# A change to a kernel

A Trainium2 kernel in raw Bass. Each change is traced through the code before it is run; then its result is given, and at the end why.

## The inputs

From the reference program:

~~~python
kernel_name = 'mk_hybrid_d1_jaxref_r4_cbfbf7'
_drawn_inputs = setup_inputs
def setup_inputs(seed: int=0):
    np.random.seed(seed)
    _w = jnp.asarray
    def _L0_attn_a_setup():
        import jax, jax.numpy as jnp
        import numpy as np
        D_MODEL = 256
        N_HEAD = 16
        SEQ = 512
        BATCH = 2
        key = jax.random.key(seed)
        x = jax.random.normal(key, (BATCH, SEQ, D_MODEL), dtype=jnp.float32)
        return {'x': x}
    _L0_attn_a_in = _L0_attn_a_setup()
    def _L0_attn_b_setup():
        import jax, jax.numpy as jnp
        import numpy as np
        B, S, D = (4, 512, 256)
        GAMMA = 1.0
        key = jax.random.key(seed)
        ks = jax.random.split(key, 9)
        scale = 1.0 / np.sqrt(D)
        return {'x': jax.random.normal(ks[0], (B, S, D), dtype=jnp.float32), 'Wq': jax.random.normal(ks[1], (D, D), dtype=jnp.float32) * scale, 'bq': jax.random.normal(ks[2], (D,), dtype=jnp.float32) * 0.01, 'Wk': jax.random.normal(ks[3], (D, D), dtype=jnp.float32) * scale, 'bk': jax.random.normal(ks[4], (D,), dtype=jnp.float32) * 0.01, 'Wv': jax.random.normal(ks[5], (D, D), dtype=jnp.float32) * scale, 'bv': jax.random.normal(ks[6], (D,), dtype=jnp.float32) * 0.01, 'Wo': jax.random.normal(ks[7], (D, D), dtype=jnp.float32) * scale, 'bo': jax.random.normal(ks[8], (D,), dtype=jnp.float32) * 0.01}
    _L0_attn_b_in = _L0_attn_b_setup()
    def _L0_ffn_setup():
        import jax, jax.numpy as jnp
        import numpy as np
        B, T, D, F_FF, E, K = (8, 512, 256, 1024, 8, 2)
        key = jax.random.key(seed)
        ks = jax.random.split(key, 6)
        s = 1.0 / np.sqrt(D)
        return {'x': jax.random.normal(ks[0], (B, T, D), jnp.float32), 'Wr': jax.random.normal(ks[1], (D, E), jnp.float32) * s, 'W1': jax.random.normal(ks[2], (E, D, F_FF), jnp.float32) * s, 'b1': jax.random.normal(ks[3], (E, F_FF), jnp.float32) * 0.01, 'W2': jax.random.normal(ks[4], (E, F_FF, D), jnp.float32) * (1.0 / np.sqrt(F_FF)), 'b2': jax.random.normal(ks[5], (E, D), jnp.float32) * 0.01}
    _L0_ffn_in = _L0_ffn_setup()
    _d = {'L0_attn_a_x': _L0_attn_a_in['x'], 'L0_attn_b_Wq': _L0_attn_b_in['Wq'], 'L0_attn_b_bq': _L0_attn_b_in['bq'], 'L0_attn_b_Wk': _L0_attn_b_in['Wk'], 'L0_attn_b_bk': _L0_attn_b_in['bk'], 'L0_attn_b_Wv': _L0_attn_b_in['Wv'], 'L0_attn_b_bv': _L0_attn_b_in['bv'], 'L0_attn_b_Wo': _L0_attn_b_in['Wo'], 'L0_attn_b_bo': _L0_attn_b_in['bo'], 'L0_ffn_Wr': _L0_ffn_in['Wr'], 'L0_ffn_W1': _L0_ffn_in['W1'], 'L0_ffn_b1': _L0_ffn_in['b1'], 'L0_ffn_W2': _L0_ffn_in['W2'], 'L0_ffn_b2': _L0_ffn_in['b2']}
    _x0 = _d['L0_attn_a_x']
    _d['L0_attn_a_x'] = jax.random.normal(jax.random.fold_in(jax.random.key(seed), 1), (2, 2048, 256), dtype=_x0.dtype)
    del _x0
    return _d
def setup_inputs(seed=0):
    import zlib
    import numpy as np
    out = dict(_drawn_inputs(seed))
    spreads = {}
    factors = {'L0_attn_b_bv': 7.633, 'L0_attn_b_bo': 8.0, 'L0_ffn_b1': 8.0, 'L0_ffn_b2': 6.736}
    for name, (base, spread) in spreads.items():
        noise = np.random.default_rng([zlib.crc32(name.encode()), seed]).standard_normal(out[name].shape)
        drawn = base * np.exp(spread * noise) if base else spread * noise
        out[name] = jnp.asarray(drawn.astype(out[name].dtype))
    for name, factor in factors.items():
        out[name] = (out[name] * factor).astype(out[name].dtype)
    return out
~~~

## The kernel

This version passes the check below. Parts that the changes do not touch are left out, as marked.

~~~python
from contextlib import ExitStack
import numpy as np
import concourse.bass as bass
from concourse import mybir
F32 = mybir.dt.float32
F32R = mybir.dt.float32r
F16 = mybir.dt.float16
U32 = mybir.dt.uint32
I32 = mybir.dt.int32
ALU = mybir.AluOpType
ACT = mybir.ActivationFunctionType
AX = mybir.AxisListType
P = 128
EPS = 1e-5
NB, S, D = 2, 2048, 256
TILES = S // P
CHUNK = 512
CHUNKS = S // CHUNK
TPC = CHUNK // P
KD = D // P
HEADS, HD = 16, 16
PAIRS = HEADS // 2
GROUPS = HEADS // 4
# ... lines 24 to 26 left out
class Program:
    def __init__(self, nc, ctx, args):
        self.nc, self.stage_sems = nc, []
        self.s_out = nc.alloc_semaphore(name="out_stored")
        self.s_x = [[nc.alloc_semaphore(name=f"x_loaded{b}_{c}") for c in range(CHUNKS)] for b in range(NB)]
# ... lines 32 to 36 left out
        sb = self.sb(ctx)
        self.x = sb("x", [P, NB * TILES, D], F32)
        self.ident = sb("ident", [P, P], F32)
        self.ident16 = sb("ident16", [P, P], F16)
        self.ones = sb("ones", [P, P], F32)
# ... lines 42 to 57 left out
    def sb(self, ctx):
        return lambda name, shape, dt: ctx.enter_context(self.nc.sbuf_tensor(name, shape, dt))
    def ps(self, ctx):
        return lambda name, shape, dt: ctx.enter_context(self.nc.psum_tensor(name, shape, dt))
    def sems(self, stage, *names):
        made = [self.nc.alloc_semaphore(name=f"{stage}_{n}") for n in names]
        self.stage_sems += made
        return made
# ... lines 66 to 69 left out
class DistanceInputs:
    def __init__(self, pr, ctx):
        sb = pr.sb(ctx)
        self.pr = pr
# ... lines 74 to 79 left out
    def load(self, sp):
        pr = self.pr
        for n, w in (("v", pr.Wv), ("o", pr.Wo), ("q", pr.Wq), ("k", pr.Wk)):
            sp.dma_start(self.raw[n], w.rearrange("(k p) n -> p k n", p=P)).then_inc(pr.s_dw, 16)
        for i, v in enumerate((pr.bq, pr.bk, pr.bv)):
            sp.dma_start(self.bias_rows[KD * i:KD * i + KD, :], v.rearrange("(k p) -> k p", p=P)).then_inc(pr.s_db, 16)
        sp.dma_start(self.bo_row, pr.bo.rearrange("(o d) -> o d", o=1)).then_inc(pr.s_db, 16)
class Norm:
    CHAIN = 11
    def __init__(self, pr, st, b):
        self.pr, self.b, self.parts = pr, b, 0
        self.s_stats, self.s_aggr, self.s_chain = pr.sems(st, f"stats{b}", f"aggr{b}", f"newton{b}")
    def stats(self, dve, t):
        dve.bn_stats(self.pr.stats[:, t, :], self.pr.x[:, self.b * TILES + t, :]).then_inc(self.s_stats, 1)
    def guess(self, dve, first=0, end=TILES):
        pr, b, self.cut = self.pr, self.b, slice(first, end)
# ... lines 96 to 101 left out
        v, y = pr.vare[:, self.cut], pr.rstd[:, b, self.cut]
        dve.tensor_scalar(v, pr.mv[:, b, self.cut, 1], EPS, None, ALU.add).then_inc(self.s_chain, 1)
# ... lines 104 to 106 left out
    def newton(self, dve, i):
        pr, done = self.pr, self.done + 3 * i
        v, y, a, c = pr.vare[:, self.cut], pr.rstd[:, self.b, self.cut], pr.newton[:, 0, self.cut], pr.newton[:, 1, self.cut]
# ... lines 110 to 125 left out
class Routing:
    def __init__(self, pr, st, b, bank):
        self.pr, self.b, self.bank = pr, b, bank
        (self.s_shift, self.s_shifts, self.s_gathered, self.s_sum, self.s_pooled, self.s_logit, self.s_logits, self.s_best,
         self.s_chosen) = pr.sems(st, f"shift{b}", f"shifts{b}", f"gathered{b}", f"sum{b}", f"pooled{b}", f"logit{b}",
                                  f"logits{b}", f"best{b}", f"chosen{b}")
    def shift(self, dve):
        pr, b = self.pr, self.b
# ... lines 134 to 138 left out
        pr, b = self.pr, self.b
# ... lines 140 to 147 left out
    def sums(self, pe):
        pe.wait_ge(self.s_gathered, TILES)
        for k in range(KD):
            mm = pe.matmul(self.bank[:, k:k + 1], self.pr.gathered[:, k * P:(k + 1) * P], self.pr.ones[:, 0:1], start=True, stop=True)
        mm.then_inc(self.s_sum, 1)
    def mean(self, dve):
        dve.wait_ge(self.s_sum, 1)
        dve.tensor_scalar(self.pr.pooled[:], self.bank[:, 0:KD], 1.0 / S, None, ALU.mult).then_inc(self.s_pooled, 1)
    def products(self, pe):
        pe.wait_ge(self.s_pooled, 1)
        pe.wait_ge(self.pr.s_wr, 16)
        for k in range(KD):
            mm = pe.matmul(self.bank[0:1, 0:E], self.pr.pooled[:, k:k + 1], self.pr.wr[:, k, :], start=(k == 0), stop=(k == KD - 1))
        mm.then_inc(self.s_logit, 1)
    def choose(self, dve):
        pr, b = self.pr, self.b
        dve.wait_ge(self.s_logit, 1)
        dve.tensor_copy(pr.logits[:], self.bank[0:1, 0:E]).then_inc(self.s_logits, 1)
# ... lines 166 to 169 left out
        dve.tensor_tensor(pr.lead[0:1, b:b + 1], pr.best[0:1, 0:1], pr.best[0:1, 1:2], ALU.subtract).then_inc(self.s_chosen, 1)
def load_batch(pr, sp, b):
    for c in range(CHUNKS):
        sp.dma_start(pr.x[:, b * TILES + c * TPC:b * TILES + (c + 1) * TPC, :],
                     pr.x_d[b, c * CHUNK:(c + 1) * CHUNK, :].rearrange("(t p) d -> p t d", p=P)).then_inc(pr.s_x[b][c], 16)
def setup(pr):
    nc = pr.nc
    s_zero, s_made = pr.sems("setup", "zero", "made")
    with ExitStack() as ctx:
        block = ctx.enter_context(nc.Block())
        @block.sync
        def _(sp):
            load_batch(pr, sp, 0)
        @block.gpsimd
        def _(pool):
            pool.memset(pr.ident[:], 0.0).then_inc(s_zero, 1)
            pool.memset(pr.ident16[:], 0.0).then_inc(s_zero, 1)
            pool.memset(pr.ones[:], 1.0).then_inc(s_made, 1)
            pool.wait_ge(s_zero, 2)
            for m in (pr.ident, pr.ident16):
                pool.affine_select(out=m[:], in_=m[:], compare_op=ALU.not_equal, fill=1.0, base=0,
                                   pattern=[[-1, P]], channel_multiplier=1).then_inc(s_made, 1)
def head_attention(pr, distance_inputs):
    nc, x = pr.nc, pr.x
    GH = 4
    GD = GH * HD
    NG = NB * GROUPS
    with ExitStack() as ctx:
        sb, ps = pr.sb(ctx), pr.ps(ctx)
        values = sb("a_values", [P, 2, TILES, GH, 32], F32)
# ... lines 200 to 206 stand in the diff
        rden = sb("a_rden", [P, TPC, GH], F32)
        onorm = sb("a_onorm", [P, TPC, GH, HD], F32)
        scores = ps("a_scores", [P, 2 * SR, CHUNK], F32)
        spare = ps("a_out", [P, 2, CHUNK], F32)
        first_norm = Norm(pr, "a", 0)
# ... lines 212 to 220 stand in the diff
                  "first": [(0, 0, CHUNK, (0, 1), (0, 0))],
                  "pair": [(1, P, 3 * P, (0, 1), (0, 0)), (3, 3 * P, P, (0, 1), (3 * P, 3 * P))],
# ... lines 223 to 228 stand in the diff
            steps += [(G, c, kind, TPC * c) for kind in ("first", "pair", "last")]
            output_end.append(len(steps))
        GS = len(steps) // NG
        units = [(n, i) for n, (G, c, kind, kt) in enumerate(steps) for i in range(UNITS[kind])]
        first_unit = [units.index((n, 0)) for n in range(len(steps))] + [len(units)]
        masks_by, masks = [], 0
        for G, c, kind, kt in steps:
            masks += UNITS[kind] * len(TRIANGLES.get(kind, ()))
            masks_by.append(masks)
        done = CHUNKS * GROUPS
        STATS_AT = {done + 1: range(TILES // 2), done + 3: range(TILES // 2, TILES)}
# ... lines 240 to 257 stand in the diff
                    dve.wait_ge(pr.s_x[0][c], 16)
                    for t in range(TPC * c, TPC * (c + 1)):
                        first_norm.stats(dve, t)
                def split(job):
                    G, cc = divmod(job, CHUNKS)
                    b, g = divmod(G, GROUPS)
                    if cc == 0 and G >= 2:
                        dve.wait_ge(s_pv, output_end[CHUNKS * (G - 1) - 1])
                    for t in range(TPC * cc, TPC * (cc + 1)):
                        dve.tensor_scalar(values[:, G % 2, t, :, 0:HD],
                                          x[:, b * TILES + t, GD * g:GD * (g + 1)].rearrange("p (h e) -> p h e", h=GH),
# ... lines 269 to 304 stand in the diff
                place(1)
                split(2)
                split(3)
                for i, (G, c) in enumerate(outputs):
                    b, g = divmod(G, GROUPS)
                    if G + 1 < NG and c >= 2:
                        jobs = [CHUNKS * (G + 1) + 2 * (c - 2) + i for i in range(2)]
                        for job in jobs:
                            split(job)
                        for job in jobs:
                            place(job)
                    if i == 1:
                        place(2)
                        place(3)
                    if i == CHUNKS + 1:
                        for s_chunk in pr.s_x[1]:
                            dve.wait_ge(s_chunk, 16)
                        second_norm.whole(dve)
                    if i in STATS_AT:
                        dve.wait_ge(s_added, CHUNKS * GROUPS)
                        for t in STATS_AT[i]:
                            next_norm.stats(dve, t)
# ... lines 327 to 331 left out
                    dve.wait_ge(s_pv, output_end[i])
                    dve.tensor_copy(osb[:, i % 2, :], spare[:, i % 2, :]).then_inc(s_ocopy, 1)
                    dve.wait_ge(s_oturn, i + 1)
                    o = spare[:, i % 2, :].rearrange("p (t j e) -> p t j e", t=TPC, j=GH)
                    dve.reciprocal(rden[:], o[:, :, :, HD]).then_inc(s_rden, 1)
                    dve.wait_ge(s_rden, i + 1)
                    dve.tensor_tensor(onorm[:], o[:, :, :, 0:HD], rden[:].unsqueeze(3).to_broadcast([P, TPC, GH, HD]),
                                      ALU.mult).then_inc(s_onorm, 1)
                    dve.wait_ge(s_onorm, i + 1)
                    xv = x[:, b * TILES + c * TPC:b * TILES + (c + 1) * TPC, GD * g:GD * (g + 1)]\
                        .rearrange("p t (j e) -> p t j e", j=GH)
                    dve.tensor_tensor(xv, xv, onorm[:], ALU.add).then_inc(s_added, 1)
                    if i == MEAN_AT:
                        routing.mean(dve)
                    if i == CHOOSE_AT:
                        routing.choose(dve)
            @block.scalar
            def _(act):
                for u in range(len(units)):
                    act.wait_ge(s_scores, u + 1)
                    if u >= UR:
                        act.wait_ge(s_pv, units[u - UR][0] + 1)
                    act.activation(probs[:, u % UR], scores[:, 2 * (u % SR):2 * (u % SR) + 2, :], ACT.Exp, scale=HD ** -0.5)\
# ... lines 355 to 374 stand in the diff
                            blocks = probs[:, u % UR].rearrange("p h (q n) -> p (h q) n", n=P)
                            for first, apart in TRIANGLES[kind]:
# ... lines 377 to 384 stand in the diff
                routed = []
# ... lines 386 to 411 stand in the diff
                    pe.wait_ge(s_ocopy, i + 1)
                    for t in range(TPC):
                        mm = pe.transpose(spare[:, i % 2, t * P:(t + 1) * P], osb[:, i % 2, t * P:(t + 1) * P], pr.ident[:])
                    mm.then_inc(s_oturn, 1)
                    turns[1] += 1
                def products(n):
                    G, c, kind, kt = steps[n]
                    i = CHUNKS * G + c
                    if kt == 0 and kind in ("full", "first"):
                        spare_free()
                    pe.wait_ge(s_exp, first_unit[n + 1])
                    pe.wait_ge(s_mask, masks_by[n])
                    for tile, skip, w, unit_of, col_of in pieces[kind]:
                        for j in range(GH):
                            u, col = first_unit[n] + unit_of[j // 2], col_of[j // 2]
                            mm = pe.matmul(spare[32 * j:32 * j + 32, i % 2, skip:skip + w], values[:, G % 2, kt + tile, j, :],
# ... lines 428 to 442 stand in the diff
                        for tile, skip, w, unit_of, col_of in pieces[kind]:
                            q0, k0 = c * CHUNK + skip, (kt + tile) * P
                            for a in range(2):
                                if first_unit[n] + unit_of[a] != u:
                                    continue
                                for h in range(2):
                                    head = slice(64 * h, 64 * h + 64)
                                    mm = pe.matmul(scores[:, 2 * (u % SR) + h, col_of[a]:col_of[a] + w], fixed[head, G % 2, a, k0:k0 + P],
                                                   moving[head, G % 2, a, q0:q0 + w], start=True, stop=True)
                        mm.then_inc(s_scores, 1)
                    if n >= LAG:
                        products(n - LAG)
                    if turned_outputs < len(outputs) and n == output_end[turned_outputs] + LAG + 1:
                        turn_out(turned_outputs)
                        turned_outputs += 1
                    if turned_outputs and n == output_end[turned_outputs - 1] + LAG + 2:
                        if turned_outputs - 1 == MEAN_AT:
                            spare_free()
                            routing.sums(pe)
                            routed.append(routing.s_pooled)
                        if turned_outputs - 1 == CHOOSE_AT:
                            spare_free()
# ... lines 465 to 477 stand in the diff
                    turn_out(i)
class NormedColumns:
    RING = 4
    def __init__(self, pr, st, sb, banks, second=None):
        self.pr, self.banks, self.second = pr, banks, second
        self.xn = sb(f"{st}_xn", [P, self.RING, D], F32)
        self.hi = sb(f"{st}_xhi", [P, KD, S], F32R)
        self.lo = sb(f"{st}_xlo", [P, KD, S], F32R)
        self.s_xn, self.s_turn, self.s_hi, self.s_lo = pr.sems(st, "xn", "turn", "xhi", "xlo")
    def bank(self, use):
        bank = self.second if self.second is not None and use == 1 else self.banks[use % len(self.banks)]
        return bank.rearrange("p (k n) -> p k n", k=KD)
    def norm(self, dve, use, b, pair):
        if use >= self.RING // 2:
            dve.wait_ge(self.s_turn, use - self.RING // 2 + 1)
        for i in range(2):
            t = 2 * pair + i
            dve.tensor_scalar(self.xn[:, (2 * use + i) % self.RING, :], self.pr.x[:, b * TILES + t, :],
                              self.pr.mv[:, b, t, 0:1], self.pr.rstd[:, b, t:t + 1], ALU.subtract, ALU.mult)\
               .then_inc(self.s_xn, 1)
    def turn(self, pe, use):
        n = len(self.banks)
        if use >= n and not (use == 1 and self.second is not None):
            pe.wait_ge(self.s_lo, use - n + 1)
        pe.wait_ge(self.s_xn, 2 * use + 2)
        for i in range(2):
            for k in range(KD):
                mm = pe.transpose(self.bank(use)[:, k, i * P:(i + 1) * P],
                                  self.xn[:, (2 * use + i) % self.RING, k * P:(k + 1) * P], self.pr.ident[:])
        mm.then_inc(self.s_turn, 1)
    def high(self, act, use, pair):
        act.wait_ge(self.s_turn, use + 1)
        act.activation(self.hi[:, :, 2 * P * pair:2 * P * (pair + 1)], self.bank(use), ACT.Copy).then_inc(self.s_hi, 1)
    def low(self, dve, use, pair):
        dve.wait_ge(self.s_hi, use + 1)
        cols = slice(2 * P * pair, 2 * P * (pair + 1))
        dve.tensor_tensor(self.lo[:, :, cols], self.bank(use), self.hi[:, :, cols].bitcast(F32), ALU.subtract)\
           .then_inc(self.s_lo, 1)
# ... lines 516 to 519 left out
def add_columns(pr, st, turn_bank, b=0, scale=None):
    s_turned, s_added = pr.sems(st, "result_turned", "result_added")
    def tensor(pe, c, half, result, s_result):
        n = c * (TPC // 2) + half
# ... lines 524 to 531 left out
    def vector(dve, c, half):
        n = c * (TPC // 2) + half
        dve.wait_ge(s_turned, n + 1)
        xv = pr.x[:, b * TILES + c * TPC + 2 * half:b * TILES + c * TPC + 2 * half + 2, :]
        turned = turn_bank[:].rearrange("p (t d) -> p t d", t=2)
        if scale is None:
            dve.tensor_tensor(xv, xv, turned, ALU.add).then_inc(s_added, 1)
        else:
            for t in range(2):
                add = dve.scalar_tensor_tensor(out=xv[:, t], in0=turned[:, t], scalar=scale[:, c % 2, 2 * half + t:2 * half + t + 1],
# ... lines 542 to 544 left out
def mixture(pr, layer, last_layer):
    nc = pr.nc
    st = f"f{layer}"
    with ExitStack() as ctx:
        sb, ps = pr.sb(ctx), pr.ps(ctx)
# ... lines 550 to 569 left out
        side = ps(f"{st}_side", [P, CHUNK], F32)
        cols = NormedColumns(pr, st, sb, [side[:]], second=misc[:])
        norms = {b: Norm(pr, st, b) for b in range(NB)}
        routing = Routing(pr, st, 1, side)
        s_tanh, s_gate, s_spread, s_gates, s_b2w, s_bturn, s_bcol = pr.sems(
            st, "tanh", "gate", "spread", "gates", "b2w", "bturn", "bcol")
        s_braw, s_wh, s_wl, s_h, s_gelu, s_hh, s_hl, s_used, s_y = pr.sems(
            st, "braw", "wh", "wl", "h", "gelu", "hh", "hl", "used", "y")
        s_raw = pr.sems(st, *[f"raw{w}_{e}_{half}" for e in range(TOPK) for half in range(2) for w in (1, 2)])
        add_tensor, add_vector, s_rturned, s_added = add_columns(pr, st, misc)
        CS = TOPK * FT
        BS = CHUNKS * CS
        steps = [(q, c, e, j) for q in range(NB) for c in range(CHUNKS) for e in range(TOPK) for j in range(FT)]
# ... lines 583 to 590 left out
        def beside(n):
            q, at = divmod(n, BS)
            work = []
            c, a = divmod(at, CS)
            last_batch = q == NB - 1
            if not (last_batch and c == CHUNKS - 1):
                first = {7: 0, 10: 1}
                pair = lambda i: (q, 2 * (c + 1) + i) if c < CHUNKS - 1 else (q + 1, i)
                for f, i in first.items():
# ... lines 600 to 623 left out
        before = [("norm", (0, 0)), ("norm", (0, 1)), ("turn", (0, 0)), ("turn", (0, 1)), ("low", (0, 0)), ("low", (0, 1)),
                  ("tanh", 0), ("gate", 0), ("spread", 0), ("gates", 0), ("turn_biases", 0), ("biases", 0)]
        before += [("weights", (0, i)) for i in range(AHEAD)]
        with nc.Block() as block:
            @block.sync
            def _(sp):
                for q in range(NB):
                    if q == 1:
                        sp.wait_ge(routing.s_chosen, 2)
                    chosen = [sp.value_load(pr.best_i[0:1, q, e:e + 1], min_val=0, max_val=E - 1) for e in range(TOPK)]
                    if q >= 1:
                        sp.wait_ge(s_bturn, q)
                    for e, n in enumerate(chosen):
                        o = TOPK * FT + KD * e
                        sp.dma_start(brow[FT * e:FT * e + FT, :], pr.b1[bass.ds(n, 1)].rearrange("o (j p) -> (o j) p", p=P)).then_inc(s_braw, 16)
                        sp.dma_start(brow[o:o + KD, :], pr.b2[bass.ds(n, 1)].rearrange("o (k p) -> (o k) p", p=P)).then_inc(s_braw, 16)
                    for e, n in enumerate(chosen):
                        for half in range(2):
                            units = slice(half * F // 2, (half + 1) * F // 2)
                            if q >= 1:
                                sp.wait_ge(s_wl, WP * (q - 1) + 8 * e + 4 * half + 4)
                            sp.dma_start(raw1[:, e, :, units], pr.W1[bass.ds(n, 1), :, units].rearrange("o (k p) f -> p (o k) f", p=P))\
                              .then_inc(s_raw[4 * e + 2 * half], 16)
                            sp.dma_start(raw2[:, e, half * FT // 2:(half + 1) * FT // 2, :],
                                         pr.W2[bass.ds(n, 1), units, :].rearrange("o (j p) d -> p (o j) d", p=P))\
                              .then_inc(s_raw[4 * e + 2 * half + 1], 16)
                if last_layer:
                    for chunk in range(NB * CHUNKS):
                        b, c = divmod(chunk, CHUNKS)
                        sp.wait_ge(s_added, (TPC // 2) * (chunk + 1))
                        sp.dma_start(pr.out_d[b, c * CHUNK:(c + 1) * CHUNK, :].rearrange("(t p) d -> p t d", p=P),
                                     pr.x[:, chunk * TPC:(chunk + 1) * TPC, :]).then_inc(pr.s_out, 16)
                    sp.wait_ge(pr.s_out, 16 * NB * CHUNKS)
            @block.tensor
            def _(pe):
# ... lines 659 to 664 left out
                def do(kind, what):
# ... lines 666 to 670 left out
                    if kind == "sums":
                        pe.wait_ge(cols.s_lo, use[0])
# ... lines 673 to 677 left out
                    elif kind == "spread":
                        pe.wait_ge(s_gate, what + 1)
                        pe.wait_ge(cols.s_lo, use[0])
                        side_free()
                        pe.matmul(side[:, 0:TOPK], pr.ones[0:1, :], gate[0:1, 4:4 + TOPK], start=True, stop=True).then_inc(s_spread, 1)
                        side_reads.append((s_gates, what + 1))
                    elif kind == "turn_biases":
                        pe.wait_ge(s_braw, 4 * 16 * (what + 1))
                        pe.wait_ge(cols.s_lo, use[0])
                        side_free()
                        pe.transpose(side[:, 0:BR], brow[:], pr.ident[0:BR, 0:BR]).then_inc(s_bturn, 1)
                        side_reads.append((s_bcol, what + 1))
                def up(n):
# ... lines 691 to 693 left out
                    if e == 0 and j == 0:
                        pe.wait_ge(cols.s_lo, (TILES // 2) * q + 2 * (c + 1))
                    if n >= 2:
                        pe.wait_ge(s_gelu, n - 1)
                    for k in range(KD):
                        mm = split_product(pe, hps[:, n % 2, :], w1h[:, e, k, j * P:(j + 1) * P], w1l[:, e, k, j * P:(j + 1) * P],
                                           cols.hi[:, k, c * CHUNK:(c + 1) * CHUNK], cols.lo[:, k, c * CHUNK:(c + 1) * CHUNK],
                                           k == 0, k == KD - 1)
                    mm.then_inc(s_h, 1)
                def down(n):
                    q, c, e, j = steps[n]
                    chunk = CHUNKS * q + c
# ... lines 706 to 717 left out
                for n in range(len(steps) + LAG):
# ... lines 719 to 722 left out
                    chunk, at = divmod(n, CS)
                    if 1 <= chunk < NB * CHUNKS and at in (4, 6):
# ... lines 725 to 728 left out
                for half in range(2):
                    add_tensor(pe, NB * CHUNKS - 1, half, ysb, s_y)
            @block.scalar
            def _(act):
                use = [0]
                def do(kind, what):
# ... lines 735 to 744 left out
                    elif kind == "weights":
                        q, i = what
                        arrived, (raw, hi, lo) = part(i)
                        act.wait_ge(arrived, 16 * (q + 1))
                        if q >= 1:
                            last = (q - 1) * BS + (CHUNKS - 1) * CS + FT * (i // 8) + 2 * (i % 8 // 2) + 2
                            act.wait_ge((s_h, s_used)[i % 2], last)
                        act.activation(hi, raw, ACT.Copy).then_inc(s_wh, 1)
# ... lines 753 to 765 left out
            def _(dve):
                normed, lows = [0], [0]
                def do(kind, what):
# ... lines 769 to 792 left out
                    elif kind == "gates":
                        q = what
                        dve.wait_ge(s_spread, q + 1)
                        dve.tensor_copy(gates[:, q, :], side[:, 0:TOPK]).then_inc(s_gates, 1)
                    elif kind == "biases":
                        q = what
                        dve.wait_ge(s_bturn, q + 1)
                        dve.tensor_copy(bcol[:, q, :], side[:, 0:BR]).then_inc(s_bcol, 1)
# ... lines 801 to 807 left out
                    elif kind == "weights":
                        q, i = what
                        arrived, (raw, hi, lo) = part(i)
                        dve.wait_ge(s_wh, WP * q + i + 1)
                        dve.tensor_tensor(lo, raw, hi.bitcast(F32), ALU.subtract).then_inc(s_wl, 1)
                def result(chunk):
                    q = chunk // CHUNKS
                    dve.wait_ge(s_used, (chunk + 1) * CS)
                    dve.wait_ge(s_b2w, 2 * (q + 1))
                    if chunk >= 1:
                        dve.wait_ge(s_rturned, (TPC // 2) * chunk)
# ... lines 819 to 823 left out
                for n, (q, c, e, j) in enumerate(steps):
# ... lines 825 to 829 left out
                    dve.scalar_tensor_tensor(out=hl[:, n % HR, :], in0=gel[:, n % HR, :], scalar=gates[:, q, e:e + 1],
                                             in1=hh[:, n % HR, :].bitcast(F32), op0=ALU.mult, op1=ALU.subtract).then_inc(s_hl, 1)
                    chunk, at = divmod(n, CS)
# ... lines 833 to 838 left out
                result(NB * CHUNKS - 1)
                for half in range(2):
                    add_vector(dve, NB * CHUNKS - 1, half)
class DistanceWeights:
    def __init__(self, pr, ctx, inputs):
        nc = pr.nc
        sb = pr.sb(ctx)
        self.hi, self.lo, self.sums, self.squares = {}, {}, inputs.sums, inputs.squares
        for name in ("q", "k", "vo"):
            self.hi[name] = sb(f"w{name}_hi", [P, KD, D], F32R)
            self.lo[name] = sb(f"w{name}_lo", [P, KD, D], F32R)
        s_vturn, s_vcol, s_vo, s_bvo, s_vo32, s_hi, s_lo, s_bias = pr.sems(
            "dw", "vturn", "vcol", "vo", "bvo", "vo32", "hi", "lo", "bias")
        (s_wide,) = pr.sems("dw", "wide")
        with ExitStack() as tmp:
# ... lines 854 to 861 left out
            s_cols, s_bias_b = pr.sems("dw", "cols", "bias_b")
            block = tmp.enter_context(nc.Block())
            @block.tensor
            def _(pe):
# ... lines 866 to 881 left out
                pe.matmul(bias[:], pr.ones[0:1, :], inputs.bo_row, start=False, stop=True).then_inc(s_bvo, 1)
            @block.vector
            def _(dve):
# ... lines 885 to 887 left out
                for k in range(KD):
                    dve.tensor_scalar(bv_wide[:, k, :], pr.ones[:], pr.bias_b[:, 2, k:k + 1], None, ALU.mult).then_inc(s_wide, 1)
# ... lines 890 to 892 left out
                for i, n in enumerate(("q", "k", "vo")):
# ... lines 894 to 897 left out
                    dve.tensor_copy(self.hi[n][:], raw[n]).then_inc(s_hi, 1)
                    dve.wait_ge(s_hi, i + 1)
                    dve.tensor_tensor(self.lo[n][:], raw[n], self.hi[n][:].bitcast(F32), ALU.subtract).then_inc(s_lo, 1)
                dve.wait_ge(s_bvo, 1)
                dve.tensor_copy(pr.bvo[:], bias[:]).then_inc(s_bias, 1)
def distance_attention(pr, w):
    nc, x = pr.nc, pr.x
    NG = NB * CHUNKS
    STEPS = NG * TILES
    LAG = 3
    with ExitStack() as ctx:
        sb, ps = pr.sb(ctx), pr.ps(ctx)
        XR, QR, DR, R = 4, 3, 2, 3
        xn = sb("d_xn", [P, 2 * KD, D], F32)
# ... lines 912 to 926 left out
        rden = sb("d_rden", [P, 2, TPC], F32)
# ... lines 928 to 933 left out
        (s_xn, s_turn, s_xhi, s_xlo, s_xb, s_v, s_vhi, s_vlo, s_p, s_hi, s_sq, s_lo, s_sqsum, s_len, s_lenc) = pr.sems(
            "d", "xn", "turn", "xhi", "xlo", "xb", "v", "vhi", "vlo", "p", "hi", "sq", "lo", "sqsum", "len", "lenc")
        (s_qk, s_dist, s_score, s_p32, s_phi, s_plo, s_acc, s_pv, s_den, s_rden, s_y, s_rturned, s_added) = pr.sems(
            "d", "qk", "dist", "score", "prob", "probhi", "problo", "acc", "pv", "den", "rden", "y", "rturned", "added")
# ... lines 938 to 943 left out
        AT = {0: [("lengths", 1), ("project", 2, 0)],
              1: [("values", 1), ("project", 2, 1), ("norm", 4)],
              2: [("values", 2), ("lengths", 2), ("project", 3, 0), ("norm", 5)],
              3: [("turn", 4), ("project", 3, 1)],
              4: [("turn", 5), ("lengths", 3), ("norm", 6)],
              5: [("values", 3), ("project", 4, 0), ("norm", 7)],
              6: [("turn", 6), ("project", 4, 1)],
              7: [("turn", 7), ("lengths", 4)],
              8: [("values", 4), ("project", 5, 0)],
              9: [("values", 5), ("project", 5, 1)],
              10: [("values", 6), ("lengths", 5), ("project", 6, 0)],
              11: [("values", 7), ("project", 6, 1)],
# ... lines 956 to 968 left out
              54: [("values", 8), ("project", 8, 1), ("norm", 13)],
              55: [("lengths", 8), ("project", 9, 0)],
              56: [("values", 9), ("project", 9, 1)],
              57: [("turn", 12), ("lengths", 9), ("project", 10, 0)],
              58: [("values", 10), ("project", 10, 1), ("norm", 14)],
              59: [("turn", 13), ("lengths", 10), ("project", 11, 0)],
              60: [("values", 11), ("project", 11, 1), ("norm", 15)],
              61: [("turn", 14), ("lengths", 11), ("project", 12, 0)],
              62: [("values", 12), ("project", 12, 1)],
              63: [("turn", 15), ("lengths", 12)],
              64: [("values", 13), ("project", 13, 0)],
              65: [("values", 14), ("project", 13, 1)],
              66: [("values", 15), ("lengths", 13)],
# ... lines 982 to 990 left out
        def turn_bank(kind, p):
            return {("turn", 1): banks[:, 0, :], ("turn", 2): banks[:, 1, :], ("values", 0): banks[:, 1, :]}.get((kind, p), turns[:])
        def pair_cols(p):
            return slice((p % XR) * 2 * P, (p % XR + 1) * 2 * P)
        def project_out(i, m):
            kind, g = tasks[i]
            if kind == "k":
                c = g % CHUNKS
# ... lines 999 to 1003 left out
        def step(n):
            chunk, kt = divmod(n, TILES)
            return chunk, kt, chunk // CHUNKS, chunk % CHUNKS == 0
        def summed(n):
            return (TILES - 1) * (n // TILES) + max(n % TILES, 1)
        with nc.Block() as block:
            @block.tensor
            def _(pe):
# ... lines 1012 to 1016 left out
                def turn(p):
                    bank = turn_bank("turn", p)
                    if p not in (1, 2):
                        free(turn_read)
                        turn_read.append((s_xlo, p + 1))
                    pe.wait_ge(s_xn, 2 * p + 2)
                    out = bank.rearrange("p (k n) -> p k n", k=KD)
                    for i in range(2):
                        for k in range(KD):
                            mm = pe.transpose(out[:, k, i * P:(i + 1) * P], xn[:, (2 * p + i) % 4, k * P:(k + 1) * P], pr.ident[:])
                    mm.then_inc(s_turn, 1)
                def values(p):
                    bank = turn_bank("values", p)
# ... lines 1030 to 1035 left out
                    for t in range(2):
                        first = (p % XR) * 2 * P + t * P
                        for k in range(KD):
                            mm = split_product(pe, bank[:, t * D:(t + 1) * D], xhi[:, k, first:first + P], xlo[:, k, first:first + P],
                                               w.hi["vo"][:, k, :], w.lo["vo"][:, k, :], k == 0, k == KD - 1)
                    mm.then_inc(s_v, 1)
                def project(i, m):
# ... lines 1043 to 1046 left out
                    elif i >= 2:
                        pe.wait_ge(s_lo, KD * (i - 1) + m + 1)
                    first = (2 * g % XR) * 2 * P
                    for k in range(KD):
                        mm = split_product(pe, outs[:, BANKS[i] + m, :], w.hi[kind][:, k, m * P:(m + 1) * P],
                                           w.lo[kind][:, k, m * P:(m + 1) * P], xhi[:, k, first:first + CHUNK],
                                           xlo[:, k, first:first + CHUNK], k == 0, k == KD - 1)
                    mm.then_inc(s_p, 1)
                def lengths(i):
# ... lines 1056 to 1059 left out
                    if kind == "q":
                        mm = pe.matmul(misc[:], pr.ones[:], square(i)[:, 0, :], start=True, stop=True)
                    else:
                        for t in range(TPC):
                            mm = pe.matmul(misc[:, t:t + 1], square(i)[:, 0, t * P:(t + 1) * P], pr.ones[:, 0:1], start=True, stop=True)
                    mm.then_inc(s_len, 1)
                def scores(n):
# ... lines 1067 to 1073 left out
                    if kt == 0:
                        pe.wait_ge(s_lo, KD * (task["q", chunk] + 1))
                    if first and kt % TPC == 0:
                        pe.wait_ge(s_lo, KD * (task["k", chunk + kt // TPC] + 1))
# ... lines 1078 to 1082 left out
                def weighted(n):
# ... lines 1084 to 1086 left out
                    elif kt == 0:
                        pe.wait_ge(s_lo, KD * ({0: 0, 1: 6, 2: 7, 4: 13, 5: 14, 6: 15}[chunk] + 1))
# ... lines 1089 to 1096 left out
                    mm.then_inc(s_pv, 1)
# ... lines 1098 to 1149 left out
            def _(act):
# ... lines 1151 to 1159 left out
                def project_high(i, m):
# ... lines 1161 to 1164 left out
                    act.activation(project_out(i, m)[0], outs[:, BANKS[i] + m, :], ACT.Identity, bias=bias).then_inc(s_hi, 1)
# ... lines 1166 to 1174 left out
                def result(chunk):
                    act.wait_ge(s_pv, TILES * (chunk + 1))
# ... lines 1177 to 1190 left out
                for n in range(STEPS):
                    chunk, kt, b, first = step(n)
                    act.wait_ge(s_dist, n + 1)
                    if first and kt % TPC == 0:
                        act.wait_ge(s_lenc, task["k", chunk + kt // TPC] + 1)
# ... lines 1196 to 1209 left out
            def _(pool):
                added = [0]
                def add_bias(p):
                    for t in (2 * p, 2 * p + 1):
                        pool.wait_ge(s_xn, t + 1)
# ... lines 1215 to 1249 left out
            def _(dve):
                def norm(p):
# ... lines 1252 to 1254 left out
                    for t in (2 * p, 2 * p + 1):
                        dve.tensor_scalar(xn[:, t % 4, :], x[:, t, :], pr.mv[:, b, t % TILES, 0:1], pr.rstd[:, b, t % TILES:t % TILES + 1],
                                          ALU.subtract, ALU.mult).then_inc(s_xn, 1)
                def low(p):
                    dve.wait_ge(s_xhi, p + 1)
                    dve.tensor_tensor(xlo[:, :, pair_cols(p)], turn_bank("turn", p).rearrange("p (k n) -> p k n", k=KD),
                                      xhi[:, :, pair_cols(p)].bitcast(F32), ALU.subtract).then_inc(s_xlo, 1)
                def values_low(p):
                    dve.wait_ge(s_vhi, p + 1)
                    t = 2 * (p % (TILES // 2))
                    dve.tensor_tensor(vlo[:, t:t + 2, :], turn_bank("values", p).rearrange("p (t d) -> p t d", t=2),
                                      vhi[:, t:t + 2, :].bitcast(F32), ALU.subtract).then_inc(s_vlo, 1)
                def project_low(i, m):
                    kind, g = tasks[i]
                    j = KD * i + m
                    dve.wait_ge(s_hi, j + 1)
                    dve.wait_ge(s_sq, j + 1)
                    hi, lo = project_out(i, m)
                    dve.scalar_tensor_tensor(out=lo, in0=outs[:, BANKS[i] + m, :], scalar=pr.bias_b[:, 0 if kind == "q" else 1, m:m + 1],
                                             in1=hi.bitcast(F32), op0=ALU.add, op1=ALU.subtract).then_inc(s_lo, 1)
                def read_lengths(i):
# ... lines 1276 to 1279 left out
                    else:
                        b, c = divmod(g, CHUNKS)
                        dve.tensor_scalar(nksq[:, b, c * TPC:(c + 1) * TPC], misc[:, 0:TPC], -1.0, None, ALU.mult).then_inc(s_lenc, 1)
                def halves(n):
                    dve.wait_ge(s_p32, n + 1)
                    if n >= R:
                        dve.wait_ge(s_pv, n - R + 1)
# ... lines 1287 to 1290 left out
                def denominators(chunk):
                    dve.wait_ge(s_den, chunk + 1)
                    dve.reciprocal(rden[:, chunk % 2, :], misc[:, 0:TPC]).then_inc(s_rden, 1)
# ... lines 1294 to 1318 left out
                for n in range(STEPS + 2):
# ... lines 1320 to 1342 left out
                    if 12 <= at < 12 + TILES // 2:
                        if at == 12:
                            dve.wait_ge(s_added, 2 * CHUNKS)
# ... lines 1346 to 1366 left out
        pr = Program(nc, ctx, args)
# ... lines 1368 to 1377 left out
        mixture(pr, 1, last_layer=True)
# ... lines 1379 to 1394 left out
~~~

## The check

Each version is built for the chip and then run in the instruction-level simulator with its race detector on. The run must end, and the outputs must be finite and agree with the reference within bounds. A version can fail by a data race, a semaphore race, a deadlock, NaN or inf, wrong values, a read of memory that it has not written, or a refusal by the build. The simulator fills memory that was never written with NaN and refuses most reads of bytes that still belong to an earlier tile.

## Change 1, to the kernel above

~~~diff
--- before.py
+++ after.py
@@ -200,7 +200,6 @@
         moving = sb("a_moving", [P, 2, GH // 2, S], F16)
         fixed = sb("a_fixed", [P, 2, GH // 2, S], F16)
         split_m = sb("a_split_m", [P, 2, TPC, GH, 2, 2, HD], F16)
-        split_f = sb("a_split_f", [P, 2, TPC, GH, 2, 2, HD], F16)
         UR, SR = 8, 3
         probs = sb("a_probs", [P, UR, 2, CHUNK], F32)
         osb = sb("a_osb", [P, 2, CHUNK], F32)
@@ -212,9 +211,9 @@
         second_norm = Norm(pr, "a2", 1)
         next_norm = Norm(pr, "a3", 0)
         routing = Routing(pr, "a", 0, spare[:, 1, :])
-        (s_ones, s_xn, s_hi, s_lo_m, s_lo_f, s_tmov, s_tfix, s_emov, s_efix, s_scores, s_exp, s_mask, s_pv, s_ocopy,
+        (s_ones, s_xn, s_hi, s_lo, s_tmov, s_emov, s_scores, s_exp, s_mask, s_pv, s_ocopy,
          s_oturn, s_rden, s_onorm, s_added) = pr.sems(
-            "a", "ones", "xn", "hi", "lo_m", "lo_f", "tmov", "tfix", "emov", "efix", "scores", "exp", "mask", "pv",
+            "a", "ones", "xn", "hi", "lo", "tmov", "emov", "scores", "exp", "mask", "pv",
             "ocopy", "oturn", "rden", "onorm", "added")
         outputs = [(G, c) for G in range(NG) for c in range(CHUNKS)]
         pieces = {"full": [(0, 0, CHUNK, (0, 1), (0, 0))],
@@ -223,6 +222,7 @@
                   "last": [(2, 2 * P, 2 * P, (0, 0), (0, 2 * P))]}
         UNITS = {"full": 2, "first": 2, "pair": 2, "last": 1}
         TRIANGLES = {"first": [(0, 4)], "pair": [(0, 4), (3, 4)], "last": [(0, 2)]}
+        s_efix = pr.sems("a", "efix0", "efix1")
         steps, output_end = [], []
         for G, c in outputs:
             steps += [(G, c, "full", kt) for kt in range(TPC * c)]
@@ -240,18 +240,28 @@
         NORM_AT = done + 5
         GATHER_AT = {done + 7: range(TILES // 2), done + 9: range(TILES // 2, TILES)}
         MEAN_AT, CHOOSE_AT = done + 9, done + 11
-        def turned(job, side):
-            G, cc = divmod(job, CHUNKS)
-            bank = side if job == 0 else 0 if cc >= 2 else 1
-            return spare[:, bank, :].bitcast(F16)
-        TURN_AT = {15: (0, 0), 17: (0, 1), 19: (1, 0), 21: (1, 1), 27: (2, 0), 29: (2, 1), 31: (3, 0), 33: (3, 1)}
-        FIRST_TURN_AT = {6: (2, 0), 7: (2, 1), 8: (3, 0), 9: (3, 1)}
+        def turned(job):
+            return spare[:, 0 if job == 0 or job % CHUNKS >= 2 else 1, :].bitcast(F16)
+        TURN_AT = {15: 0, 19: 1, 27: 2, 31: 3}
+        FIRST_TURN_AT = {6: 2, 8: 3}
+        SWAPPED = {0: 0, 1: 2, 2: 1, 3: 3}
+        FIXED = 2 * len(SWAPPED) * 16
         with nc.Block() as block:
             @block.sync
             def _(sp):
                 load_batch(pr, sp, 1)
                 sp.dma_start(pr.wr[:], pr.Wr.rearrange("(k p) e -> p k e", p=P)).then_inc(pr.s_wr, 16)
                 distance_inputs.load(sp)
+                for job in range(CHUNKS * NG):
+                    G, cc = divmod(job, CHUNKS)
+                    cut = slice(cc * CHUNK, (cc + 1) * CHUNK)
+                    sp.wait_ge(s_emov, job + 1)
+                    if job >= 2:
+                        sp.wait_ge(s_efix[job % 2], FIXED * (job // 2))
+                    for h in range(2):
+                        for to, of in SWAPPED.items():
+                            a, b = 4 * HD * h + HD * to, 4 * HD * h + HD * of
+                            sp.dma_start(fixed[a:a + HD, G % 2, :, cut], moving[b:b + HD, G % 2, :, cut]).then_inc(s_efix[job % 2], 16)
             @block.vector
             def _(dve):
                 def statistics(c):
@@ -269,36 +279,24 @@
                                           pr.mv[:, b, t, 0:1], pr.rstd[:, b, t:t + 1], ALU.subtract, ALU.mult).then_inc(s_xn, 1)
                     if job >= 2:
                         dve.wait_ge(s_tmov, job - 1)
-                        dve.wait_ge(s_tfix, job - 1)
                     dve.wait_ge(s_xn, TPC * (job + 1))
                     v = values[:, G % 2, TPC * cc:TPC * (cc + 1), :, 0:HD].rearrange("p t h e -> p (t h) e")
                     twice = v.unsqueeze(2).to_broadcast([P, TPC * GH, 2, HD])
                     m = split_m[:, job % 2].rearrange("p t h i j e -> p (t h) i j e")
-                    f = split_f[:, job % 2].rearrange("p t h i j e -> p (t h) i j e")
-                    dve.tensor_copy(f[:, :, 0, :, :], twice).then_inc(s_hi, 1)
                     dve.tensor_copy(m[:, :, :, 0, :], twice).then_inc(s_hi, 1)
-                    dve.wait_ge(s_hi, 2 * job + 2)
-                    dve.tensor_tensor(m[:, :, :, 1, :], twice, m[:, :, :, 0, :], ALU.subtract).then_inc(s_lo_m, 1)
-                def place_moving(job):
+                    dve.wait_ge(s_hi, job + 1)
+                    dve.tensor_tensor(m[:, :, :, 1, :], twice, m[:, :, :, 0, :], ALU.subtract).then_inc(s_lo, 1)
+                def place(job):
                     G, cc = divmod(job, CHUNKS)
                     cut = slice(cc * CHUNK, (cc + 1) * CHUNK)
                     dve.wait_ge(s_tmov, job + 1)
-                    dve.tensor_copy(moving[:, G % 2, :, cut], turned(job, 0).rearrange("p (r n) -> p r n", r=GH // 2)).then_inc(s_emov, 1)
-                def place_fixed(job):
-                    G, cc = divmod(job, CHUNKS)
-                    cut = slice(cc * CHUNK, (cc + 1) * CHUNK)
-                    dve.wait_ge(s_tfix, job + 1)
-                    dve.tensor_copy(fixed[:, G % 2, :, cut], turned(job, 1).rearrange("p (r n) -> p r n", r=GH // 2)).then_inc(s_efix, 1)
-                def place(job):
-                    place_moving(job)
-                    place_fixed(job)
+                    dve.tensor_copy(moving[:, G % 2, :, cut], turned(job).rearrange("p (r n) -> p r n", r=GH // 2)).then_inc(s_emov, 1)
                 statistics(0)
                 first_norm.rest(dve, 0, TPC)
                 split(0)
                 statistics(1)
-                place_moving(0)
+                place(0)
                 statistics(2)
-                place_fixed(0)
                 statistics(3)
                 first_norm.rest(dve, TPC, TILES)
                 split(1)
@@ -355,20 +353,8 @@
                        .then_inc(s_exp, 1)
             @block.gpsimd
             def _(pool):
-                def split_low(job):
-                    G, cc = divmod(job, CHUNKS)
-                    pool.wait_ge(s_hi, 2 * job + 2)
-                    v = values[:, G % 2, TPC * cc:TPC * (cc + 1), :, 0:HD].rearrange("p t h e -> p (t h) e")
-                    f = split_f[:, job % 2].rearrange("p t h i j e -> p (t h) i j e")
-                    pool.tensor_tensor(f[:, :, 1, :, :], v.unsqueeze(2).to_broadcast([P, TPC * GH, 2, HD]), f[:, :, 0, :, :],
-                                       ALU.subtract).then_inc(s_lo_f, 1)
-                split_low(0)
                 pool.memset(values[:, :, :, :, HD:32].rearrange("p s t h e -> p (s t h) e"), 1.0).then_inc(s_ones, 1)
                 for n, (G, c, kind, kt) in enumerate(steps):
-                    if n == 2:
-                        split_low(1)
-                    if n in (3, 4):
-                        split_low(n - 1)
                     if kind in TRIANGLES:
                         for u in range(first_unit[n], first_unit[n + 1]):
                             pool.wait_ge(s_exp, u + 1)
@@ -377,8 +363,6 @@
                                 tri = blocks[:, first::apart, :]
                                 pool.affine_select(out=tri, in_=tri, compare_op=ALU.is_ge, fill=0.0, base=0,
                                                    pattern=[[0, tri.shape[1]], [1, P]], channel_multiplier=-1).then_inc(s_mask, 1)
-                    if n % GS + 1 in TURN_AT and TURN_AT[n % GS + 1][1] == 0 and G + 1 < NG:
-                        split_low(CHUNKS * (G + 1) + TURN_AT[n % GS + 1][0])
             @block.tensor
             def _(pe):
                 turns = [0, 0]
@@ -386,26 +370,20 @@
                 def spare_free():
                     sides, outs = turns
                     if sides:
-                        pe.wait_ge(s_emov, (sides + 1) // 2)
-                        pe.wait_ge(s_efix, sides // 2)
+                        pe.wait_ge(s_emov, sides)
                     if outs:
                         pe.wait_ge(s_added, outs)
                     for s_read in routed:
                         pe.wait_ge(s_read, 1)
                     routed.clear()
-                def turn(job, side):
+                def turn(job):
                     spare_free()
-                    if side == 0:
-                        pe.wait_ge(s_lo_m, job + 1)
-                    else:
-                        pe.wait_ge(s_lo_f, job + 1)
-                    split, turned_job = ((split_m, s_tmov), (split_f, s_tfix))[side]
+                    pe.wait_ge(s_lo, job + 1)
                     for t in range(TPC):
                         for r in range(GH // 2):
-                            mm = pe.transpose(turned(job, side)[:, (r * TPC + t) * P:(r * TPC + t + 1) * P],
-                                              split[:, job % 2, t, 2 * r:2 * r + 2].rearrange("p a i j e -> p (a i j e)"),
-                                              pr.ident16[:])
-                    mm.then_inc(turned_job, 1)
+                            mm = pe.transpose(turned(job)[:, (r * TPC + t) * P:(r * TPC + t + 1) * P],
+                                              split_m[:, job % 2, t, 2 * r:2 * r + 2].rearrange("p a i j e -> p (a i j e)"), pr.ident16[:])
+                    mm.then_inc(s_tmov, 1)
                     turns[0] += 1
                 def turn_out(i):
                     spare_free()
@@ -428,15 +406,14 @@
                                            probs[:, u % UR, j % 2, col:col + w], start=(kt == 0 and kind in ("full", "first")),
                                            stop=(kind == "last"), skip_group_check=True)
                     mm.then_inc(s_pv, 1)
-                turn(0, 0)
-                turn(0, 1)
+                turn(0)
                 pe.wait_ge(s_ones, 1)
                 turned_outputs = 0
                 LAG = 2
                 for n, (G, c, kind, kt) in enumerate(steps):
                     if kt == 0 and kind in ("full", "first"):
                         pe.wait_ge(s_emov, CHUNKS * G + c + 1)
-                        pe.wait_ge(s_efix, CHUNKS * G + c + 1)
+                        pe.wait_ge(s_efix[(CHUNKS * G + c) % 2], FIXED * ((CHUNKS * G + c) // 2 + 1))
                     for u in range(first_unit[n], first_unit[n + 1]):
                         if u >= SR:
                             pe.wait_ge(s_exp, u - SR + 1)
@@ -465,13 +442,11 @@
                             routing.products(pe)
                             routed.append(routing.s_logits)
                     if n == output_end[0] - 1:
-                        turn(1, 0)
-                        turn(1, 1)
+                        turn(1)
                     if G == 0 and n in FIRST_TURN_AT:
-                        turn(*FIRST_TURN_AT[n])
+                        turn(FIRST_TURN_AT[n])
                     if n % GS in TURN_AT and G + 1 < NG:
-                        job, side = TURN_AT[n % GS]
-                        turn(CHUNKS * (G + 1) + job, side)
+                        turn(CHUNKS * (G + 1) + TURN_AT[n % GS])
                 for n in range(len(steps) - LAG, len(steps)):
                     products(n)
                 for i in range(turned_outputs, len(outputs)):
~~~

### Trace

1. The hunks in order.
 - `split_f` is removed. SBUF use shrinks.
 - `s_lo_m`, `s_lo_f`, `s_tfix` and the old `s_efix` go. `s_lo` and a two-element list `s_efix` (`efix0`, `efix1`) come, so there is one semaphore fewer.
 - `turned(job)`, `TURN_AT` and `FIRST_TURN_AT` lose `side`. `SWAPPED` and `FIXED` are new.
 - Sync: eight SBUF-to-SBUF DMAs per job fill `fixed` from `moving`.
 - DVE: `split` makes only `m`, and `place` writes only `moving`.
 - Pool: all `split_low` calls go.
 - PE: one `turn` per job, `spare_free` waits on `s_emov` for `sides`, and scores wait on `s_efix[(CHUNKS * G + c) % 2]`.

2. Does the row permutation give the old `fixed`? In `m`, axes are (i, j, e). `m[:, :, :, 0, :]` is hi and `m[:, :, :, 1, :]` is lo, for both i. A head's four 16-row blocks after the transpose are hi, lo, hi, lo. The old `f` had i=0 hi and i=1 lo, for both j: hi, hi, lo, lo. `SWAPPED` gives block 0 from 0 (hi), 1 from 2 (hi), 2 from 1 (lo), 3 from 3 (lo). That matches, and both lo parts come from the same subtraction. Offsets are `4 * HD * h + HD * to`: h=0 covers rows 0..63 and h=1 covers 64..127, as in `head = slice(64 * h, 64 * h + 64)`. All 128 rows are written, for both `r` and 512 columns.

3. Is the DMA operand legal? Each moves [16, 2, 512] F16 on both sides, with partitions in dim 0 only and no cast or transpose. Start partitions are multiples of 16, which a DMA may use. Descriptor counts are tiny, since a run is 1 KiB.

4. Semaphore arithmetic. `FIXED = 2 * 4 * 16 = 128`, and a job posts 8 × 16 = 128. Job 0 brings `efix0` to 128, job 1 brings `efix1` to 128. For job 2, SP waits `efix0 >= 128 * 1`; for job 31 it waits `efix1 >= 128 * 15 = 1920`. PE wants 128 * (job // 2 + 1): 128 for job 0, 2048 for job 31. Could job 2's increments satisfy PE's wait for job 0? Job 2 is issued only after all 128 of job 0 are in. The Trainium skill's DMA page warns that an early completion of a later DMA can fill the count of an earlier one on a shared semaphore; the parity split with the SP wait excludes this. Within one job, both waiters demand the full total.

5. Source readiness for the DMA. SP has `sp.wait_ge(s_emov, job + 1)`, and `place(job)` increments it on the DVE copy that writes the same `cut`. Thirty-two jobs need thirty-two places: 0, 1, 2, 3 explicitly, then `jobs` at c=2 and c=3 for G=0..6 give 4..31.

6. Overwrite of `fixed`: may the DMA for job 8 (G=2, slot 0) hit PE reads of G=0? `s_emov >= 9` follows DVE's `s_tmov >= 9`, which follows turn(8) on PE at n=36+15=51. All G=0 scores precede it on PE, and the tensor engine page says matmuls complete in program order. The chain PE to DVE to SP orders the write after the reads.

7. Overwrite of `moving`: DVE writes slot 0 for job 8 while the DMA of job 0 may still be reading? PE waited on `s_efix` for jobs 0..3 at steps 0, 3, 10 and 21, before turn(8) at 51. DVE waits for that turn. The DMA reads are therefore finished. The last case, job 31 over job 23 (G=5), has its turn in group 6, after PE's waits for all G=5 jobs. It is closed the same way.

8. `split_m` and `s_hi`. One `s_hi` increment per job is left, and the wait is now `job + 1`. The lo subtraction reads hi after this same-engine wait. Slot reuse: job 2 waits `s_tmov >= 1` and job 3 waits `>= 2`. PE turns run 0, 1, 2, 3 in order, so the counts identify the jobs. PE waits `s_lo >= job + 1`, behind which hi has also landed. No Pool reader of `values[..., 0:HD]` remains, and with `split_f` and its transposes gone the removed `s_tfix` guards nothing. Pool's memset touches columns HD:32 only and PE still waits `s_ones`.

9. PSUM banks at the start. turn(0) uses bank 0. Step 0 waits `emov >= 1` and `efix0 >= 128`. At n=2, `products(0)` calls `spare_free` with sides=1, so it waits for place(0) before writing bank 0. turn(1) then uses bank 1, while output 0 stays in bank 0. Output 1 starts at n=5 in bank 1 behind `s_emov >= 2`. At n=6, `turn_out(0)` runs, then turn(2) waits `s_added >= 1` and takes bank 0. At n=8, turn(3) waits `s_emov >= 3`. Output 2 reaches bank 0 at n=12, behind `s_emov >= 4`.

10. A middle group. Steps: c0 0..2, c1 3..9, c2 10..20, c3 21..35. Output c1 is turned out at 13 in bank 1. Turns at 15 and 19 use bank 1 while c2 accumulates in bank 0. c3 starts products at 23 in bank 1 after `spare_free`. Output c2 is turned out at 24, and turns at 27 and 31 use bank 0 while c3 is in bank 1. Routing sums at 14 finish with `s_pooled` before the turn at 15. A 2-byte transpose clearing its bank's bits therefore never meets an open accumulation.

11. Deadlock? Start: split(0), turn(0), place(0), SP DMA, scores. `split(1)` runs before DVE blocks in `place(1)`. PE reaches n=2 with exp and mask for step 0 only, from ACT and Pool, neither waiting on DVE. Then turn(1) lets place(1) go, SP sends job 1, and step 3 proceeds. At i=1 DVE waits in place(2) and place(3). PE gets to n=6 after `turn_out(0)` and `s_added >= 1`, which i=0 already supplied, and n=8 needs only place(2). At c=2, DVE splits both jobs first, then places. PE reaches 15 and 19 without needing output c2 evacuated. SP queues batch 1 and the weight loads before any new wait, so `pr.s_x[1]` still arrives.

12. Stage end: the final `s_efix` increments are both awaited by PE at steps of jobs 30 and 31, so later reuse of the bytes or semaphores is behind them.

13. Weighing: the riskiest new access is the DMA reading `moving` and writing `fixed` two groups later. It is closed by `sp.wait_ge(s_emov, job + 1)` together with PE's `s_efix` wait before each chunk's scores. No fault emerged in the printed lines; the omitted ones can hold only a stale name. The forecast is a pass.

Verdict before the run: it passes the check (chance of passing: 88 in 100).

### Result

The version passed the check. It also gave the right result on a Trainium2 chip.

## Why change 1 passed

A near version failed with a semaphore race:

~~~text
SemaphoreRace: PE (I-3475) waits for semaphore $138 a_efix >= 384, which can be met by SP (I-116) (incremented it to 272), SP (I-117) (incremented it to 288), SP (I-118) (incremented it to 304), SP (I-119) (incremented it to 320), SP (I-120) (incremented it to 336), SP (I-121) (incremented it to 352), SP (I-122) (incremented it to 368), SP (I-123) (incremented it to 384) and also by SP (I-119) (incremented it to 320), SP (I-120) (incremented it to 336), SP (I-121) (incremented it to 352), SP (I-122) (incremented it to 368), SP (I-123) (incremented it to 384), SP (I-125) (incremented it to 400), SP (I-126) (incremented it to 416), SP (I-127) (incremented it to 432): on hardware the wait may p [cut]
~~~

From that version to this one:

~~~diff
--- before.py
+++ after.py
@@ -212,7 +212,7 @@
         next_norm = Norm(pr, "a3", 0)
         routing = Routing(pr, "a", 0, spare[:, 1, :])
-        (s_ones, s_xn, s_hi, s_lo, s_tmov, s_emov, s_efix, s_scores, s_exp, s_mask, s_pv, s_ocopy,
+        (s_ones, s_xn, s_hi, s_lo, s_tmov, s_emov, s_scores, s_exp, s_mask, s_pv, s_ocopy,
          s_oturn, s_rden, s_onorm, s_added) = pr.sems(
-            "a", "ones", "xn", "hi", "lo", "tmov", "emov", "efix", "scores", "exp", "mask", "pv",
+            "a", "ones", "xn", "hi", "lo", "tmov", "emov", "scores", "exp", "mask", "pv",
             "ocopy", "oturn", "rden", "onorm", "added")
         outputs = [(G, c) for G in range(NG) for c in range(CHUNKS)]
@@ -223,4 +223,5 @@
         UNITS = {"full": 2, "first": 2, "pair": 2, "last": 1}
         TRIANGLES = {"first": [(0, 4)], "pair": [(0, 4), (3, 4)], "last": [(0, 2)]}
+        s_efix = pr.sems("a", "efix0", "efix1")
         steps, output_end = [], []
         for G, c in outputs:
@@ -245,4 +246,5 @@
         FIRST_TURN_AT = {6: 2, 8: 3}
         SWAPPED = {0: 0, 1: 2, 2: 1, 3: 3}
+        FIXED = 2 * len(SWAPPED) * 16
         with nc.Block() as block:
             @block.sync
@@ -255,8 +257,10 @@
                     cut = slice(cc * CHUNK, (cc + 1) * CHUNK)
                     sp.wait_ge(s_emov, job + 1)
+                    if job >= 2:
+                        sp.wait_ge(s_efix[job % 2], FIXED * (job // 2))
                     for h in range(2):
                         for to, of in SWAPPED.items():
                             a, b = 4 * HD * h + HD * to, 4 * HD * h + HD * of
-                            sp.dma_start(fixed[a:a + HD, G % 2, :, cut], moving[b:b + HD, G % 2, :, cut]).then_inc(s_efix, 16)
+                            sp.dma_start(fixed[a:a + HD, G % 2, :, cut], moving[b:b + HD, G % 2, :, cut]).then_inc(s_efix[job % 2], 16)
             @block.vector
             def _(dve):
@@ -410,5 +414,5 @@
                     if kt == 0 and kind in ("full", "first"):
                         pe.wait_ge(s_emov, CHUNKS * G + c + 1)
-                        pe.wait_ge(s_efix, 2 * len(SWAPPED) * 16 * (CHUNKS * G + c + 1))
+                        pe.wait_ge(s_efix[(CHUNKS * G + c) % 2], FIXED * ((CHUNKS * G + c) // 2 + 1))
                     for u in range(first_unit[n], first_unit[n + 1]):
                         if u >= SR:
~~~

The weakest place is the count that tells PE that `fixed` has landed. Each job sends eight DMAs of 16, so `FIXED` is 128, and completions of different DMAs can mix.

The near version put all jobs on one `a_efix`. PE's wait for 384 (chunk 2, 128 * 3) could be met by SP I-116 to I-123, job 2's eight DMAs (272 to 384). The message says it could also be met by a set that leaves out I-116 to I-118 and takes I-125 to I-127, likely job 3's. PE could then read `fixed` rows of job 2 that had not landed.

Here jobs alternate over `s_efix[job % 2]`, so job 3 counts on the other semaphore. The next job on the same one, job 4, is held by `sp.wait_ge(s_efix[job % 2], FIXED * (job // 2))`, which is 256 on `efix0`, exactly job 0 plus job 2. PE's wait for chunk 2 is 128 * (2 // 2 + 1) = 256 as well, so only those increments can meet it. With these counts, both the split and the SP wait are needed.

The rule for DMAs on one semaphore, as here, is that an increment which a wait did not count must be ordered after the wait or after the increments that it counted. The Trainium skill's page on DMA gives the cause: two DMAs in flight on one semaphore can fill each other's count, and nothing orders DMAs across the engines.

The trace in hindsight. The forecast was right. Step 4 decided it: it gives 128 per job, 1920 and 2048 for job 31, and names both the parity split and the SP wait; these numbers recount correctly. Step 13 ranks the reuse of `fixed` and `moving` as riskiest, while the near run points at the count of step 4. Its remark that omitted lines "can hold only a stale name" is a guess. Step 10 follows the routing sums but not `routing.products`, which run at the fifth step of the next group, in bank 1, before chunk 1's products begin there. The pass settles the deadlock question of step 11 and the DMA operands of step 3; the separate chip run gave the right result.

To carry over. When several DMAs per job replace one compute write, check that each DMA of a later job on the semaphore whose cumulative count a consumer awaits is ordered after that wait or after the increments that it counted. With alternating semaphores, look also for the issuer's wait on the full earlier count, or an order after the consumer's wait, before each one is used again.
